# A change to a kernel

A Trainium2 kernel in raw Bass. Each change is traced through the code before it is run; then its result is given, and at the end why.

## The inputs

The reference program's inputs, by name, type and shape:

~~~text
L0_attn_x: float32 [1, 2048, 128]
L0_attn_w: float32 [128]
L0_attn_u: float32 [128]
L0_attn_rk: float32 [128]
L0_attn_rv: float32 [128]
L0_attn_rr: float32 [128]
L0_attn_crk: float32 [128]
L0_attn_crr: float32 [128]
L0_attn_Wk: float32 [128, 128]
L0_attn_Wv: float32 [128, 128]
L0_attn_Wr: float32 [128, 128]
L0_attn_Wck: float32 [512, 128]
L0_attn_Wcv: float32 [128, 512]
L0_attn_Wcr: float32 [128, 128]
L0_attn_ln1_g: float32 [128]
L0_attn_ln1_b: float32 [128]
L0_attn_ln2_g: float32 [128]
L0_attn_ln2_b: float32 [128]
L0_ffn_Wqkv: float32 [6, 128, 3072]
L0_ffn_q_scale: float32 [6, 64]
L0_ffn_k_scale: float32 [6, 64]
L0_ffn_Wo: float32 [6, 1024, 128]
L0_ffn_ln_g: float32 [6, 128]
L0_ffn_ln_b: float32 [6, 128]
L0_ffn_W1: float32 [6, 128, 682]
L0_ffn_b1: float32 [6, 682]
L0_ffn_W2: float32 [6, 341, 128]
L0_ffn_b2: float32 [6, 128]
L1_attn_Wk: float32 [32, 128]
L1_attn_Wv: float32 [32, 128]
L1_attn_Wq: float32 [32, 128]
L1_attn_Wo: float32 [128, 32]
L1_attn_ckw: float32 [32, 4]
L1_attn_ckb: float32 [32]
L1_attn_cvw: float32 [32, 4]
L1_attn_cvb: float32 [32]
L1_attn_cqw: float32 [32, 4]
L1_attn_cqb: float32 [32]
L1_attn_mW1: float32 [32, 32]
L1_attn_mW2: float32 [32, 32]
L1_attn_aW: float32 [32, 128]
L1_attn_ab: float32 [32]
L1_attn_eW: float32 [32, 128]
L1_attn_eb: float32 [32]
L1_attn_tW: float32 [32, 128]
L1_attn_tb: float32 [32]
L1_attn_norm_g: float32 [128]
L1_attn_gW: float32 [128, 128]
L1_attn_gb: float32 [128]
L1_ffn_W1: float32 [128, 512]
L1_ffn_b1: float32 [512]
L1_ffn_A1: float32 [3, 128, 8]
L1_ffn_B1: float32 [3, 8, 512]
L1_ffn_R1: float32 [128, 3]
L1_ffn_W2: float32 [512, 128]
L1_ffn_b2: float32 [128]
L1_ffn_A2: float32 [3, 512, 8]
L1_ffn_B2: float32 [3, 8, 128]
L1_ffn_R2: float32 [512, 3]
L2_attn_w_qkv: float32 [128, 3072]
L2_attn_w_out: float32 [1024, 128]
L2_attn_b_out: float32 [128]
L2_ffn_fast_b: float32 [16, 16]
L2_ffn_w_fc: float32 [512, 128]
L2_ffn_w_proj: float32 [128, 512]
L2_ffn_u: float32 [512, 16]
L2_ffn_v: float32 [16, 128]
L2_ffn_gate: float32 []
L3_attn_qkv_w: float32 [384, 128]
L3_attn_qkv_b: float32 [384]
L3_attn_out_w: float32 [128, 128]
L3_attn_out_b: float32 [128]
L3_attn_decay_alpha: float32 [16]
L3_ffn_W1: float32 [512, 128]
L3_ffn_b1: float32 [512]
L3_ffn_W2: float32 [128, 512]
L3_ffn_b2: float32 [128]
~~~

## The kernel

This version passes the check below. Parts that the changes do not touch are left out, as marked.

~~~python
from contextlib import ExitStack
import numpy as np
import concourse.bass as bass
from concourse import mybir
ALU = mybir.AluOpType
ACT = mybir.ActivationFunctionType
AX = mybir.AxisListType
F32 = mybir.dt.float32
BF16 = mybir.dt.bfloat16
P = 128
T = 2048
CH = 512
# ... lines 13 to 39 left out
def program(nc, d, out, stages=(0, 1, 2, 3), branches="af"):
    with ExitStack() as ctx:
# ... lines 42 to 46 left out
        def S(name):
            if "_in" in name and name not in whole:
                whole[name] = ctx.enter_context(nc.semaphore(name))
            if name in whole:
                return whole[name]
            mine = named.setdefault(scope["branch"], {})
            if name not in mine:
                mine[name] = SHARED[len(mine)]
            return mine[name]
        def sb(name, shape, dt=F32):
            return ctx.enter_context(nc.sbuf_tensor(name, shape, dt))
        PS = ctx.enter_context(nc.psum_tensor("banks", [P, 8, CH], F32))
# ... lines 59 to 64 left out
        arena = Arena(sb("arena", [P, ASIZE])[:, :], ASIZE)
# ... lines 66 to 81 left out
        def store_act(act):
            for c in range(NCH):
                act.wait_ge(S("y_turned"), c + 1)
                nc.scalar.activation(xtok[:, 4 * c:4 * c + 4].rearrange("p a b -> p (a b)"), PS[:, c], ACT.Copy).then_inc(S("y_ready"), 1)
# ... lines 86 to 140 left out
        arena.at = NORM_END
# ... lines 142 to 202 left out
        def lf_load_scales(sp, l):
            sp.dma_start(lf_qsk, d["lf_qsk"][l].broadcast_to([P, 4 * DH])).then_inc(S("lf_qs_in"), 16)
# ... lines 205 to 267 left out
        arena.at = LF_EARLY
# ... lines 269 to 277 left out
        arena.at = LF_LATE
# ... lines 279 to 298 left out
        def rw_pe(pe):
# ... lines 300 to 320 left out
            def key(c):
# ... lines 322 to 384 left out
            key(0)
            value(0)
            receptance(0)
            key(1)
            receptance(1)
            key(2)
# ... lines 391 to 394 left out
            key(3)
# ... lines 396 to 440 left out
        def rw_act(act):
            def tables(name):
                nc.scalar.preload_act_table_set(name)
            def load(c):
                act.wait_ge(S("x_turned"), c + 1)
                nc.scalar.activation(ck(xT, c), PS[:, c], ACT.Copy).then_inc(S("xT_ready"), 1)
# ... lines 447 to 595 left out
        def rw_dve(dve):
# ... lines 597 to 614 left out
            def top(c):
                dve.wait_ge(S("rw_k"), c + 1)
                st(nc.vector.tensor_tensor_scan(sh(rw_M, c), PS[:, BK], v("w").broadcast_to([P, CH]), rw_M[:, c * CH:c * CH + 1], ALU.max, ALU.add))
# ... lines 618 to 962 left out
        def lf_act(act):
            def block_in(n, l):
# ... lines 965 to 969 left out
                nc.scalar.activation(lf_xb[0:DH, n % 4], lf_y[0:DH, 1 + t * P:1 + (t + 1) * P], ACT.Copy).then_inc(S("lf_xb"), 1)
                nc.scalar.activation(lf_xb[DH:P, n % 4], lf_y[DH:P, t * P:(t + 1) * P], ACT.Copy).then_inc(S("lf_xb"), 1)
# ... lines 972 to 986 left out
            def keep_q(n, l):
                if n >= 2:
                    act.wait_ge(S("lf_s"), l * NB + (n - 1))
                for j in range(2):
                    act.wait_ge(S("lf_tq"), l * 2 * NB + (2 * n + j + 1))
                    nc.scalar.activation(lf_qT[n % 2][:, 4 * j:4 * j + 4].rearrange("p a b -> p (a b)"), PS[:, 6 + j], ACT.Copy, scale=8.0).then_inc(S("lf_qT"), 1)
            def keep_k(n, l):
                act.wait_ge(S("lf_tk"), l * NB + (n + 1))
                k = PS[:, 4:6].rearrange("p a (b c) -> p (a b) c", c=P)
                nc.scalar.activation(lf_kT[n % 2][:, :, WIN:WIN + P], k, ACT.Copy)
                nc.scalar.activation(lf_kT[(n + 1) % 2][:, :, 0:WIN], k[:, :, P - WIN:P], ACT.Copy, scale=lf_one[:, 0:1]).then_inc(S("lf_kT"), 1)
            def keep_v(n, l):
# ... lines 999 to 1005 left out
                nc.scalar.activation(lf_V[n % 4], PS[:, 6:8].rearrange("p a b -> p (a b)"), ACT.Copy).then_inc(S("lf_v"), 1)
# ... lines 1007 to 1010 left out
            def keep_o(n, l):
# ... lines 1012 to 1014 left out
                nc.scalar.activation(lf_OT[n % 2].rearrange("p a (w q) -> p w a q", q=2 * WIN), PS[:, 0:2].rearrange("p w (a q) -> p w a q", q=2 * WIN),
                                     ACT.Copy).then_inc(S("lf_ot"), 1)
            def shifted(c, l):
# ... lines 1018 to 1021 left out
                nc.scalar.activation(lf_xc[0:DH], ck(lf_y2[:, 1:T + 1], f)[0:DH], ACT.Copy).then_inc(S("lf_xs"), 1)
                nc.scalar.activation(lf_xc[DH:P], ck(lf_y2, f)[DH:P], ACT.Copy).then_inc(S("lf_xs"), 1)
# ... lines 1024 to 1080 left out
        def lf_dve(dve):
# ... lines 1082 to 1104 left out
            def scale(n, l):
# ... lines 1106 to 1108 left out
                nc.vector.tensor_tensor(lf_qn.rearrange("p (a b) -> p a b", b=DH), PS[:, 0:4].rearrange("p a (h e) -> p (a h) e", e=DH),
                                        lf_ri.unsqueeze(2).broadcast_to([P, 2 * HEADS, DH]), ALU.mult).then_inc(S("lf_qn"), 1)
            def table(n, l):
# ... lines 1112 to 1115 left out
                for j, x in enumerate("qk"):
                    nc.vector.tensor_tensor(ck(lf_ra[:, n % 2], j, INNER).rearrange("p (h e) -> p h e", e=DH), ck(lf_qn, j, INNER).rearrange("p (h e) -> p h e", e=DH),
                                            lf_tb[:, n % 2, 2 * j * DH:(2 * j + 1) * DH].unsqueeze(1).broadcast_to([P, HEADS, DH]), ALU.mult).then_inc(S("lf_ra" + x), 1)
            def soft(n, l):
# ... lines 1120 to 1123 left out
                nc.vector.tensor_tensor(lf_E, s, lf_st[:, 0].unsqueeze(2).broadcast_to([P, HEADS, 2 * WIN]), ALU.subtract).then_inc(S("lf_sub"), 1)
# ... lines 1125 to 1129 left out
            def probs(n, l):
                dve.wait_ge(S("lf_rsum"), l * NB + (n + 1))
                nc.vector.tensor_tensor(lf_E2.rearrange("p (s h) k -> p h s k", s=2), lf_E.rearrange("p h (s k) -> p h s k", s=2),
                                        lf_st[:, 1].unsqueeze(2).unsqueeze(3).broadcast_to([P, HEADS, 2, WIN]), ALU.mult).then_inc(S("lf_prob"), 1)
# ... lines 1134 to 1196 left out
        def lf_pool(pool):
# ... lines 1198 to 1205 left out
            def rotate(n, l):
# ... lines 1207 to 1212 left out
                for j, x in enumerate("qk"):
# ... lines 1214 to 1217 left out
                    for e in range(2):
                        nc.gpsimd.tensor_tensor(r[:, :, e * H2:(e + 1) * H2], q[:, j, :, (1 - e) * H2:(2 - e) * H2],
                                                s[:, j, 1, e * H2:(e + 1) * H2].unsqueeze(1).broadcast_to([P, HEADS, H2]), ALU.mult).then_inc(S("lf_rb"), 1)
# ... lines 1221 to 1228 left out
        arena.at = 2 * NORM_END
# ... lines 1230 to 1250 left out
        def tf_early_sp(L):
            def f(sp):
# ... lines 1253 to 1255 left out
                if L == 2:
# ... lines 1257 to 1259 left out
                    sp.dma_start(tf_gate, d["tf2_gate"].broadcast_to([P, 1])).then_inc(S(n + "w_in"), 16)
# ... lines 1261 to 1307 left out
        def tf_fast_act(act):
            act.wait_ge(S("tf2_fv"), 1)
            nc.scalar.activation(tf_fv[0:16], PS[0:16, 0, 0:P], ACT.Copy).then_inc(S("tf2_fv_kept"), 1)
            act.wait_ge(S("tf2_uv"), 1)
            nc.scalar.activation(tf_uv.rearrange("p a b -> p (a b)"), PS[:, 1], ACT.Copy, scale=tf_gate).then_inc(S("tf2_uv_kept"), 1)
        def tf_turned_act(act, L):
            for j, t in enumerate((tf_inT, tf_outT)):
                act.wait_ge(S(f"tf{L}_turned"), j + 1)
                nc.scalar.activation(t.rearrange("p a b -> p (a b)"), PS[:, 2 + j], ACT.Copy).then_inc(S(f"tf{L}_wT"), 1)
# ... lines 1317 to 1331 left out
        def tf_early_dve(dve, L):
# ... lines 1333 to 1342 left out
            else:
                dve.wait_ge(S(n + "mean"), 1)
                st(nc.vector.tensor_reduce(tf_sum[:, 0:1], PS[:, 0, 0:HT], AX.X, ALU.add))
                st(nc.vector.tensor_scalar(tf_scale[:, 0:HT], tf_sum[:, 0:1].broadcast_to([P, HT]), 1 / (HT * P), 1e-8, ALU.mult, ALU.max))
# ... lines 1347 to 1583 left out
        def at_act(act):
# ... lines 1585 to 1591 left out
            def turned(l, i):
# ... lines 1593 to 1596 left out
                nc.scalar.activation(at_PT[x][:, :, 4 * b:4 * b + n, t % 2 * P + at_D:(t % 2 + 1) * P],
                                     PS[:, 5, 0:n * P].rearrange("p (h a b) -> p h a b", h=2, b=at_D), ACT.Copy).then_inc(S("at_ptB"), 1)
            def inverse(l, q):
# ... lines 1600 to 1602 left out
                nc.scalar.activation(at_R, PS[:, 7], ACT.Copy).then_inc(S("at_rk"), 1)
            def made(l, c, i):
                take(at_made(c, i), l * 24 + (12 * (c // 8 + 1) + at_made(c, i) + 1), (c // 8 + 1) % 2)
            def take(u, n, p, bank=7):
# ... lines 1607 to 1610 left out
                if j == 0:
                    nc.scalar.activation(ck(at_q[p], g), PS[:, bank], ACT.Copy, scale=at_w[:, 3 * P:3 * P + 1]).then_inc(S("at_q"), 1)
                else:
                    nc.scalar.activation(at_V[p][:, 4 * g:4 * g + 4].rearrange("p a b -> p (a b)"), PS[:, bank], ACT.Copy).then_inc(S("at_v"), 1)
# ... lines 1615 to 1716 left out
        def at_pool(pool):
            def widen(l, q):
# ... lines 1719 to 1722 left out
                nc.gpsimd.tensor_copy(at_rw.rearrange("p (a b) -> p a b", b=at_D), at_rx.rearrange("p a b -> p (a b)").unsqueeze(2).broadcast_to([P, 8, at_D])).then_inc(S("at_wide"), 1)
# ... lines 1724 to 1729 left out
        arena.at = NORM_END
        MD, MC = 32, 64
        NM = T // MC
# ... lines 1733 to 1735 left out
        tt_T = [arena.f32(4 * MD) for _ in range(2)]
        tt_woT = arena.f32(P)
        tt_gw = arena.f32(P)
        tt_L = arena.f32_3(NM, 6 * MD)
        tt_vt = arena.f32_3(NM, MD)
        tt_R = arena.f32_3(NM, MC)
        tt_RR = arena.f32_3(NM, MC)
# ... lines 1743 to 1745 left out
        tt_H = [arena.f32(MC) for _ in range(2)]
# ... lines 1747 to 1749 left out
        tt_dpf = arena.f32(MC)
        tt_n = arena.f32(4)
        tt_hq = arena.f32(MC)
        tt_m2 = arena.f32(MC)
        tt_vf = arena.f32(T)
        tt_nth = arena.f32_3(8, NCH)
        tt_ec, tt_ec2 = arena.f32_3(NM, 2), arena.f32_3(NM, 2)
        tt_k2 = arena.f32(NM)
# ... lines 1758 to 1782 left out
        row_v, lo, tok = slice(0, 32), slice(32, 64), slice(64, 128)
        key, hi, top = slice(0, 64), slice(64, 96), slice(96, 128)
        NC8 = CH // MC
        s0, rest, end = slice(0, 1), slice(1, MC), slice(MC - 1, MC)
        def part(buf, rows, c):
            return ck(buf, c)[rows].rearrange("p (n t) -> p n t", t=MC)
        def of(c):
            return slice(NC8 * c, NC8 * (c + 1))
        def one(buf, rows, n):
            return buf[rows, n * MC:(n + 1) * MC]
        def tt_sp(sp):
# ... lines 1794 to 1798 left out
            sp.dma_start(tt_T[0][key], d["tt_st"]).then_inc(S("tt_w_in"), 16)
# ... lines 1800 to 1804 left out
            for c in range(NCH):
                sp.wait_ge(S("tt_decay"), c + 1)
                for b in range(1, 3):
                    sp.dma_start(tt_L[key, of(c), 2 * MD * b:2 * MD * (b + 1)], tt_L[key, of(c), 0:2 * MD]).then_inc(S("tt_decay_in"), 16)
            at_early_sp(sp)
        def tt_rounds(eng, grad, ret):
            for n in range(NM):
                grad(n, n % 2, (lambda j: ret(n - 1, (n - 1) % 2, j)) if n else None)
        def tt_pe(pe):
# ... lines 1814 to 1822 left out
            def tokens(c, bank, first, last):
# ... lines 1824 to 1829 left out
                for i in range(first, last):
                    m = nc.tensor.matmul(PS[tok, bank, i * MC:(i + 1) * MC], part(tt_c, key, c)[:, i], ident[key, 0:64], start=True, stop=True)
                m.then_inc(S("tt_turned"), last - first)
            def rates(bank):
                pe.wait_ge(S("tt_theta"), 1)
                for i in range(NC8):
                    m = nc.tensor.matmul(PS[key, bank, NCH * i:NCH * (i + 1)], tt_th[:, i * MC:(i + 1) * MC], tt_mask[:, P:P + NCH], start=True, stop=True)
                m.then_inc(S("tt_rates"), 1)
            def key_query(c, bank, first, last):
# ... lines 1839 to 1841 left out
                for i in range(first, last):
                    m = nc.tensor.matmul(PS[tok, bank, i * MC:(i + 1) * MC], part(tt_c, lo, c)[:, i], part(tt_q0, lo, c)[:, i], start=True, stop=True)
# ... lines 1844 to 1877 left out
            projected(3)
            pe.wait_ge(S("tt_xp"), 2)
            tokens(0, 1, 0, 8)
            pe.wait_ge(S("tt_th"), 1)
            pe.wait_ge(S("mo_ar_in"), 16)
            for t in range(NB):
                m = nc.tensor.matmul(PS[:, 4, t * EZ:(t + 1) * EZ], ck(xn, t, P), mo_ar1, start=True, stop=True)
            m.then_inc(S("mo_z"), 1)
            pe.wait_ge(S("tt_th"), 2)
            mean(1, 5)
            pe.wait_ge(S("tt_th"), 3)
            key_query(0, 6, 0, 8)
            pe.wait_ge(S("tt_th"), NCH)
            mean(2, 7)
            pe.wait_ge(S("tt_xpd"), 2)
            rates(2)
            def hidden(q, m):
                u = 4 * q + m
                b = 4 + 2 * (u % 2)
                if u < 2:
                    pe.wait_ge(S("mo_zT"), NCH)
                else:
                    pe.wait_ge(S("mo_relu"), u - 1)
                    pe.wait_ge(S("mo_relud"), u - 1)
                for i in range(2):
                    nc.tensor.matmul(PS[:, b + i], mo_w1[:, m], ck(xn, 2 * q + i), start=True, stop=False, skip_group_check=True)
                for i in range(2):
                    o = 64 * i
                    nc.tensor.matmul(PS[:, b + i], mo_bm1[o:o + 32, m], mo_zT0[o:o + 32, q], start=False, stop=True, skip_group_check=True).then_inc(S("mo_hid"), 1)
            def second(c):
                pe.wait_ge(S("mo_relud" if c % 2 else "mo_relu"), 4 * (c // 2) + 4)
                if c < 2:
                    pe.wait_ge(S("tt_ogated"), NCH)
                else:
                    pe.wait_ge(S("mo_zg"), 2)
                    pe.wait_ge(S("mo_zT"), NCH + 2)
                for m in range(4):
                    nc.tensor.matmul(PS[32 * m:32 * m + 32, c % 2], mo_ar2[:, m], mo_h[c][:, m], start=True, stop=True).then_inc(S("mo_zm"), 1)
            def back(q):
                pe.wait_ge(S("mo_zp"), 2 * q + 2)
                for i in range(8):
                    t = nc.tensor.matmul(PS[:, 0, i * 32:(i + 1) * 32], mo_zp[:, i // 4, i % 4 * P:(i % 4 + 1) * P], mo_stack, start=True, stop=True)
                t.then_inc(S("mo_z"), 1)
            def turn(q):
                pe.wait_ge(S("mo_zg"), q + 2)
                for i in range(8):
                    o = 64 * (i // 4)
                    t = nc.tensor.matmul(PS[o:o + 32, 1, i % 4 * P:(i % 4 + 1) * P], mo_zg[:, i], ident, start=True, stop=True)
                    if i % 4 == 3:
                        t.then_inc(S("mo_tz"), 1)
            def base(c, bank):
                for m in range(4):
                    t = nc.tensor.matmul(PS[:, bank], mo_w2[:, m], mo_h[c][:, m], start=(m == 0), stop=False, skip_group_check=True)
            def mend(c, bank):
                o = 64 * (c % 2)
                pe.wait_ge(S("mo_zT"), NCH + c + 1)
                nc.tensor.matmul(PS[:, bank], mo_bm2[o:o + 32], mo_zT[o:o + 32], start=False, stop=True, skip_group_check=True).then_inc(S("mo_out"), 1)
            def grad(n, p, ret):
                c, s, h = n // NC8, tt_T[p], tt_H[p]
                if n:
                    pe.wait_ge(S("tt_w1"), n)
                else:
                    pe.wait_ge(S("tt_aa"), 1)
                nc.tensor.matmul(PS[lo, 0, 0:MC], s[lo, 0:32], one(tt_c, lo, n), start=True, stop=True).then_inc(S("tt_zf"), 1)
                nc.tensor.matmul(PS[tok, 0, 0:32], one(tt_c, lo, n), s[lo, 0:32], start=True, stop=True).then_inc(S("tt_zt"), 1)
                if n == 0:
                    pe.wait_ge(S("tt_kts"), 1)
                    pe.wait_ge(S("tt_vt"), 1)
                if n:
                    pe.wait_ge(S("tt_w2"), n)
# ... lines 1948 to 1965 stand in the diff
                    pe.wait_ge(S("tt_decay_in"), 32 * (c + 1))
                L = tt_L[:, n]
                pe.wait_ge(S("tt_cl"), n + 1)
                nc.tensor.matmul(PS[key, 6, 0:32], L[:, 0:64], s[:, 0:32], start=True, stop=True).then_inc(S("tt_u1"), 1)
                pe.wait_ge(S("tt_hs"), n + 1)
# ... lines 1971 to 1976 stand in the diff
                    if n % NC8 == 0:
                        pe.wait_ge(S("tt_read"), n // NC8 + 1)
                        pe.wait_ge(S("tt_wq"), n // NC8 + 1)
                    pe.wait_ge(S("tt_cl"), n + 1)
                    if n:
                        pe.wait_ge(S("tt_ret"), n)
                    nc.tensor.matmul(PS[key, 3, 0:MC], s[:, 0:64], tt_R[:, n], start=True, stop=True).then_inc(S("tt_rz"), 1)
                if j == 1:
                    pe.wait_ge(S("tt_rh"), n + 1)
                    nc.tensor.matmul(PS[tok, 3, 64:128], tt_H[p][lo], tt_hq[lo], start=True, stop=True).then_inc(S("tt_rkh"), 1)
                if j == 2:
                    pe.wait_ge(S("tt_rm"), n + 1)
                    nc.tensor.matmul(PS[lo, 3, 128:192], s[:, 64:96], tt_m2, start=True, stop=True).then_inc(S("tt_rout"), 1)
            tt_rounds(pe, grad, ret)
            ret(NM - 1, 1, 0)
            pe.wait_ge(S("mo_w_in"), 16 * 8)
            hidden(0, 0)
            ret(NM - 1, 1, 1)
            hidden(0, 1)
            ret(NM - 1, 1, 2)
            hidden(0, 2)
            pe.wait_ge(S("tt_ret"), NM)
            for c in range(NCH):
                nc.tensor.matmul(PS[:, c], tt_woT[lo], ck(tt_ret, c)[lo], start=True, stop=True).then_inc(S("tt_o"), 1)
            hidden(0, 3)
            for c in range(NCH):
                pe.wait_ge(S("tt_osq"), c + 1)
                pe.wait_ge(S("tt_okept"), c + 1)
                nc.tensor.matmul(PS[:, c], avg, ck(tt_osq, c), start=True, stop=True).then_inc(S("tt_oms"), 1)
            hidden(1, 0)
            for c in range(NCH):
                gates(c)
            hidden(1, 1)
            second(0)
            second(1)
            back(0)
            base(0, 2)
            hidden(1, 2)
            base(1, 3)
            turn(0)
            hidden(1, 3)
            mend(0, 2)
            mend(1, 3)
            second(2)
            second(3)
            base(2, 4)
            back(1)
            base(3, 5)
            turn(1)
            mend(2, 4)
            mend(3, 5)
        def tt_act(act):
            gb = tt_cw[0:96, 5:6]
            def inputs(c):
                act.wait_ge(S("tt_kvq"), c + 1)
                nc.scalar.activation(ck(tt_xp[:, 3:T + 3], c), PS[:, c], ACT.Copy).then_inc(S("tt_xp"), 1)
            def sigmoids(c):
                act.wait_ge(S("tt_gates"), c + 1)
                nc.scalar.activation(ck(tt_gate, c)[0:64], PS[0:64, 4 + c], ACT.Sigmoid, bias=gb[0:64]).then_inc(S("tt_sig"), 1)
            def thetas(c):
                nc.scalar.activation(tt_th[32 * c:32 * c + 32], PS[hi, 4 + c], ACT.Identity, bias=gb[hi]).then_inc(S("tt_th"), 1)
            def of_bank(rows, bank):
                return PS[rows, bank].rearrange("p (n t) -> p n t", t=MC)
            def keep_e(c, bank):
                act.wait_ge(S("tt_me"), c + 1)
                act.wait_ge(S("tt_delta_in"), 16)
                act.wait_ge(S("tt_set"), 5)
                nc.scalar.activation(part(tt_e, key, c)[:, :, rest], of_bank(key, bank)[:, :, rest], ACT.Identity, bias=0.05)
                nc.scalar.activation(part(tt_e, hi, c)[:, :, rest], of_bank(row_v, bank)[:, :, rest], ACT.Identity, bias=0.05)
                nc.scalar.activation(part(tt_X, hi, c)[:, :, s0], of_bank(row_v, bank)[:, :, s0], ACT.Identity, bias=0.05).then_inc(S("tt_ee"), 1)
            def keep_a(c, bank):
                nc.scalar.activation(part(tt_X, top, c)[:, :, s0], of_bank(top, bank)[:, :, s0], ACT.Identity, scale=-1.0, bias=1.0)
                nc.scalar.activation(part(tt_a, tok, c)[:, :, rest], of_bank(tok, bank)[:, :, rest], ACT.Identity, scale=-1.0, bias=1.0)
                nc.scalar.activation(part(tt_a, key, c)[:, :, rest], of_bank(tok, bank)[:, :, rest], ACT.Identity, scale=-1.0, bias=1.0).then_inc(S("tt_aa"), 1)
            def queries(c):
                act.wait_ge(S("tt_conv"), c + 1)
                nc.scalar.activation(ck(tt_q0, c)[lo], ck(tt_c, c)[hi], ACT.Copy).then_inc(S("tt_q0"), 1)
                nc.scalar.activation(ck(tt_vf, c)[lo], ck(tt_c, c)[row_v], ACT.Copy).then_inc(S("tt_vf"), 1)
            def keep_tokens(c, bank):
# ... lines 2056 to 2058 left out
                z = of_bank(tok, bank)
                nc.scalar.activation(tt_kk[tok], z[:, :, 32:64], ACT.Square).then_inc(S("tt_kk"), 1)
                nc.scalar.activation(tt_vt[tok, of(c)], z[:, :, 0:32], ACT.Copy).then_inc(S("tt_vt"), 1)
            def rows_ab(c):
                act.wait_ge(S("tt_scan"), 2 * c + 2)
                nc.scalar.activation(tt_RR[key, of(c)], part(tt_Y, tok, c), ACT.Copy).then_inc(S("tt_rows"), 1)
            def experts_turned(c):
                act.wait_ge(S("mo_tz"), 4 * c + 4)
                o = slice(64 * (c % 2), 64 * (c % 2) + 32)
                nc.scalar.activation(mo_zT0[o, c // 2], PS[32 * c:32 * c + 32, 4], ACT.Copy).then_inc(S("mo_zT"), 1)
# ... lines 2069 to 2085 left out
            act.wait_ge(S("tt_w_in"), 16 * 4)
            nc.scalar.preload_act_table_set("sigmoid_and_others")
            inputs(0)
            sigmoids(0)
            inputs(1)
            sigmoids(1)
            thetas(0)
            keep_e(0, 0)
            keep_a(0, 0)
            thetas(1)
            for c in range(2, NCH):
                sigmoids(c)
                thetas(c)
            nc.scalar.preload_act_table_set(LN_EXP_SET)
            act.wait_ge(S("tt_th"), NCH)
            nc.scalar.activation(tt_spl, tt_th, ACT.Abs).then_inc(S("tt_sp"), 1)
            act.wait_ge(S("tt_sp"), 1)
            nc.scalar.activation(tt_spl, tt_spl, ACT.Exp, scale=-1.0).then_inc(S("tt_sp"), 1)
            act.wait_ge(S("tt_sp"), 2)
            nc.scalar.activation(tt_spl, tt_spl, ACT.Ln, bias=1.0).then_inc(S("tt_sp"), 1)
            keep_tokens(0, 1)
            act.wait_ge(S("mo_sub"), 1)
            nc.scalar.activation(mo_g0, mo_g0, ACT.Exp).then_inc(S("mo_exp"), 1)
            nc.scalar.preload_act_table_set("silu_and_others")
            def relu(q, m):
                u = 4 * q + m
                act.wait_ge(S("mo_hid"), 2 * u + 1)
                nc.scalar.activation(mo_h[2 * q][:, m], PS[:, 4 + 2 * (u % 2)], ACT.Relu, bias=mo_b1[:, m:m + 1]).then_inc(S("mo_relu"), 1)
            def keep(c):
                act.wait_ge(S("mo_zm"), 4 * c + 4)
                if c >= 2:
                    act.wait_ge(S("mo_z"), 2)
                nc.scalar.activation(mo_zp[:, c % 2], PS[:, c % 2], ACT.Copy).then_inc(S("mo_zp"), 1)
            def exps(q):
                act.wait_ge(S("mo_sub"), q + 2)
                nc.scalar.activation(mo_g, mo_g, ACT.Exp).then_inc(S("mo_exp"), 1)
            def turned(c):
                o = slice(64 * (c % 2), 64 * (c % 2) + 32)
                act.wait_ge(S("mo_tz"), NB + c + 1)
                if c >= 2:
                    act.wait_ge(S("mo_out"), c - 1)
                nc.scalar.activation(mo_zT[o], PS[o, 1], ACT.Copy).then_inc(S("mo_zT"), 1)
            def outs(c):
                act.wait_ge(S("tt_o"), c + 1)
                nc.scalar.activation(ck(tt_osq, c), PS[:, c], ACT.Square).then_inc(S("tt_osq"), 1)
                nc.scalar.activation(ck(tt_o, c), PS[:, c], ACT.Copy, scale=v("norm_g")).then_inc(S("tt_okept"), 1)
            def deviation(c):
                act.wait_ge(S("tt_oms"), c + 1)
                nc.scalar.activation(ck(tt_ors, c), PS[:, c], ACT.Ln, bias=tt_eps[:, 0:1]).then_inc(S("tt_oln"), 1)
                act.wait_ge(S("tt_oln"), c + 1)
                nc.scalar.activation(ck(tt_ors, c), ck(tt_ors, c), ACT.Exp, scale=-0.5).then_inc(S("tt_ostd"), 1)
            def scaled_keys(n, at, x, name):
                nc.scalar.activation(tt_L[tok, n, at:at + 32], x, ACT.Copy, scale=tt_ec2[tok, n, 0:1])
                nc.scalar.activation(tt_L[tok, n, at + 32:at + 64], x, ACT.Copy, scale=tt_ec2[tok, n, 1:2]).then_inc(S(name), 1)
            def grad(n, p, ret):
                act.wait_ge(S("tt_zf"), n + 1)
                nc.scalar.activation(tt_H[p][lo], PS[lo, 0, 0:MC], ACT.Silu).then_inc(S("tt_hf"), 1)
                act.wait_ge(S("tt_zt"), n + 1)
                nc.scalar.activation(tt_Z[p][tok, 96:128], PS[tok, 0, 0:32], ACT.Silu).then_inc(S("tt_ht"), 1)
                nc.scalar.activation(tt_tanh[tok], PS[tok, 0, 0:32], ACT.Tanh, scale=0.5).then_inc(S("tt_tanh"), 1)
                act.wait_ge(S("tt_ht"), n + 1)
                nc.scalar.activation(tt_j[0][tok], tt_Z[p][tok, 96:128], ACT.Square, scale=2.0, accum_out=tt_n[tok, 0:1]).then_inc(S("tt_sq"), 1)
                if n % NC8 == 0:
                    act.wait_ge(S("tt_ec"), n // NC8 + 1)
                if n < NM - 1:
                    scaled_keys(n, 64, tt_Z[p][tok, 96:128], "tt_hs")
                if ret:
                    ret(0)
                if n < NM - 1:
# ... lines 2155 to 2166 stand in the diff
                    nc.scalar.activation(tt_hq[lo], PS[lo, 3, 0:MC], ACT.Silu).then_inc(S("tt_rh"), 1)
                    nc.scalar.activation(PS[key, 3, 64:128], PS[key, 3, 0:MC], ACT.Silu).then_inc(S("tt_rh2"), 1)
                else:
                    act.wait_ge(S("tt_rout"), n + 1)
                    nc.scalar.activation(one(tt_ret, lo, n), PS[lo, 3, 128:192], ACT.Copy).then_inc(S("tt_ret"), 1)
            tt_rounds(act, grad, ret)
            ret(NM - 1, 1, 0)
            relu(0, 0)
            ret(NM - 1, 1, 1)
            nc.scalar.preload_act_table_set(LN_EXP_SET)
            relu(0, 1)
            relu(0, 2)
            for c in range(NCH):
                outs(c)
            relu(0, 3)
            for c in range(NCH):
                deviation(c)
            relu(1, 0)
            keep(0)
            keep(1)
            relu(1, 1)
            exps(0)
            relu(1, 2)
            turned(0)
            turned(1)
            relu(1, 3)
            keep(2)
            keep(3)
            exps(1)
            turned(2)
            turned(3)
        def tt_dve(dve):
            st = Steps(dve, S("tt_step"))
            st(nc.vector.memset(tt_xp[:, 0:3], 0.0))
            nc.vector.memset(tt_eps, 1e-6).then_inc(S("tt_eps"), 1)
            dve.wait_ge(S("tt_w_in"), 16 * 4)
            def logits(z, g, st_, k):
                s = nc.vector.tensor_reduce(st_[:, 0], z[:, :, ER:EZ], AX.X, ALU.max)
                s.then_inc(S("mo_max"), 1)
                dve.wait_ge(S("mo_max"), k + 1)
                nc.vector.tensor_tensor(g, z[:, :, ER:EZ], st_[:, 0].unsqueeze(2).broadcast_to([P, st_.shape[2], EX]), ALU.subtract).then_inc(S("mo_sub"), 1)
            def weights(g, st_, k):
                dve.wait_ge(S("mo_exp"), k + 1)
                nc.vector.tensor_reduce(st_[:, 1], g, AX.X, ALU.add).then_inc(S("mo_sum"), 1)
                dve.wait_ge(S("mo_sum"), 2 * k + 1)
                nc.vector.reciprocal(st_[:, 1], st_[:, 1]).then_inc(S("mo_sum"), 1)
                dve.wait_ge(S("mo_sum"), 2 * k + 2)
                nc.vector.scalar_tensor_tensor(out=g, in0=g, scalar=1 / RK, in1=st_[:, 1].unsqueeze(2).broadcast_to([P, st_.shape[2], EX]), op0=ALU.mult, op1=ALU.mult).then_inc(S("mo_gate"), 1)
            def gated(z, g, zg, k):
                dve.wait_ge(S("mo_gate"), k + 1)
                dve.wait_ge(S("tt_set"), 9)
                for e in range(EX):
                    f = slice(e * RK, (e + 1) * RK)
                    t = nc.vector.tensor_tensor(zg[:, :, f], z[:, :, f], g[:, :, e:e + 1].broadcast_to([P, zg.shape[1], RK]), ALU.mult)
                t.then_inc(S("mo_zg"), 1)
            z0 = PS[:, 4, 0:NB * EZ].rearrange("p (t f) -> p t f", f=EZ)
            z1 = PS[:, 0, 0:2 * P].rearrange("p (t f) -> p t f", f=32)
            def route(q):
                dve.wait_ge(S("mo_z"), q + 2)
                logits(z1, mo_g, mo_st, q + 1)
                weights(mo_g, mo_st, q + 1)
                if q:
                    dve.wait_ge(S("mo_tz"), NB + 2)
                gated(z1, mo_g, mo_zg, q + 1)
            def added(c, bank):
                dve.wait_ge(S("mo_out"), c + 1)
                nc.vector.scalar_tensor_tensor(out=ck(xT, c), in0=PS[:, bank], scalar=v("l1b2"), in1=ck(xT, c), op0=ALU.add, op1=ALU.add).then_inc(S("x_ffn1"), 1)
            def relu(q, m):
                u = 4 * q + m
# ... lines 2236 to 2267 left out
            def decays(c):
                dve.wait_ge(S("tt_scan"), 2 * c + 2)
                dve.wait_ge(S("tt_set"), 6)
                nc.vector.tensor_tensor(tt_L[key, of(c), 32:64], mo_stack[tok].unsqueeze(1).broadcast_to([64, NC8, 32]), part(tt_Y, tok, c)[:, :, end].broadcast_to([64, NC8, 32]), ALU.mult)
                nc.vector.tensor_tensor(tt_L[row_v, of(c), 0:32], mo_stack[hi].unsqueeze(1).broadcast_to([32, NC8, 32]), part(tt_X, hi, c)[:, :, end].broadcast_to([32, NC8, 32]), ALU.mult).then_inc(S("tt_decay"), 1)
            def weighted(c):
                nc.vector.tensor_tensor(tt_R[key, of(c)], part(tt_c, tok, c), part(tt_Y, tok, c), ALU.mult).then_inc(S("tt_wq"), 1)
            def keep_rates():
                dve.wait_ge(S("tt_rates"), 1)
                nc.vector.tensor_copy(tt_nth[key], PS[key, 2, 0:NCH * NC8].rearrange("p (a b) -> p a b", b=NCH)).then_inc(S("tt_nth"), 1)
                dve.wait_ge(S("tt_nth"), 1)
            def ends(c):
                nth = tt_nth[key, :, c:c + 1]
                nc.vector.tensor_tensor(tt_ec[tok, of(c), 0:1], part(tt_X, key, c)[:, :, end], nth, ALU.mult)
                nc.vector.tensor_tensor(tt_ec[tok, of(c), 1:2], part(tt_Y, key, c)[:, :, end], nth, ALU.mult).then_inc(S("tt_ec1"), 1)
                dve.wait_ge(S("tt_ec1"), c + 1)
                nc.vector.tensor_scalar(tt_ec2[tok, of(c)], tt_ec[tok, of(c)], 2.0, None, ALU.mult).then_inc(S("tt_ec"), 1)
            def keys(c, bank):
                dve.wait_ge(S("tt_ec"), c + 1)
                dve.wait_ge(S("tt_vt"), c + 1)
                k = PS[tok, bank].rearrange("p (n f) -> p n f", f=MC)[:, :, 32:64]
                nc.vector.tensor_tensor(tt_L[tok, of(c), 0:64].rearrange("p n (b f) -> p n b f", b=2), k.unsqueeze(2).broadcast_to([64, NC8, 2, 32]),
                                        tt_ec[tok, of(c)].unsqueeze(3).broadcast_to([64, NC8, 2, 32]), ALU.mult).then_inc(S("tt_kts"), 1)
            def squares(c):
                dve.wait_ge(S("tt_kk"), c + 1)
                nc.vector.tensor_reduce(tt_k2[tok, of(c)], tt_kk[tok], AX.X, ALU.add).then_inc(S("tt_k2"), 1)
            def reads(c):
                nc.vector.scalar_tensor_tensor(out=tt_RR[tok, of(c)], in0=part(tt_Y, key, c), scalar=2.0, in1=tt_nth[key, :, c:c + 1].broadcast_to([64, NC8, MC]), op0=ALU.mult, op1=ALU.mult).then_inc(S("tt_rc"), 1)
            def mixed(c, bank):
                dve.wait_ge(S("tt_rc"), c + 1)
                dve.wait_ge(S("tt_kq"), NC8 * (c + 1))
                nc.vector.scalar_tensor_tensor(out=tt_R[tok, of(c)], in0=tt_RR[tok, of(c)], scalar=0.5, in1=PS[tok, bank].rearrange("p (n t) -> p n t", t=MC), op0=ALU.mult, op1=ALU.mult).then_inc(S("tt_read"), 1)
# ... lines 2300 to 2303 left out
                    gated(z0, mo_g0, mo_zg0, 0)
                if k == 0:
                    reads(c - 1)
                    mixed(c - 1, 6)
                if c < NCH:
                    if k == 1:
                        conv(c, 0)
                        conv(c, 1)
                    if k == 2:
                        conv(c, 2)
                        conv(c, 3)
                    if k == 3:
                        scan_x(c)
                    if k == 4:
                        scan_y(c)
                    if k == 5:
                        ends(c)
                        decays(c)
                    if k == 6:
                        keys(c, 5)
                        squares(c)
            def prepare_late(n):
                c, k = n // NC8 + 1, n % NC8
                if c < NCH and k == 5:
                    weighted(c)
            for j in range(4):
                conv(0, j)
            inputs(2)
            inputs(3)
            dve.wait_ge(S("tt_conv"), 1)
            dve.wait_ge(S("tt_aa"), 1)
            nc.vector.tensor_copy(ck(tt_q0, 0)[lo], ck(tt_c, 0)[hi]).then_inc(S("tt_q0"), 1)
            nc.vector.tensor_copy(ck(tt_vf, 0)[lo], ck(tt_c, 0)[row_v]).then_inc(S("tt_vf"), 1)
            scan_x(0)
            scan_y(0)
            decays(0)
            weighted(0)
            dve.wait_ge(S("tt_sp"), 3)
            nc.vector.scalar_tensor_tensor(out=tt_th, in0=tt_th, scalar=0.0, in1=tt_spl, op0=ALU.max, op1=ALU.add).then_inc(S("tt_theta"), 1)
            dve.wait_ge(S("mo_z"), 1)
            logits(z0, mo_g0, mo_st0, 0)
            keep_rates()
            ends(0)
            keys(0, 1)
            squares(0)
            def grad(n, p, ret):
                c, z = n // NC8, tt_Z[p]
                def twice(t):
                    return t.unsqueeze(1).broadcast_to([MC, 2, 32])
                def halves(t):
                    return t.rearrange("p (b f) -> p b f", b=2)
                prepare(n)
                dve.wait_ge(S("tt_tanh"), n + 1)
                if n:
                    dve.wait_ge(S("tt_dz"), n)
                nc.vector.scalar_tensor_tensor(out=tt_A[tok], in0=tt_tanh[tok], scalar=1.0, in1=z[tok, 96:128], op0=ALU.subtract, op1=ALU.mult).then_inc(S("tt_A"), 1)
                if n % NC8 == 0:
                    dve.wait_ge(S("tt_vf"), c + 1)
                dve.wait_ge(S("tt_pf"), n + 1)
                nc.vector.tensor_tensor(tt_dpf[lo], PS[lo, 1, 0:MC], one(tt_vf, lo, n), ALU.subtract).then_inc(S("tt_dpf"), 1)
                dve.wait_ge(S("tt_A"), n + 1)
                nc.vector.tensor_tensor(tt_B[tok], tt_tanh[tok], tt_A[tok], ALU.subtract).then_inc(S("tt_B"), 1)
                dve.wait_ge(S("tt_pt"), n + 1)
                nc.vector.tensor_tensor(z[tok, 64:96], PS[tok, 1, 0:32], tt_vt[tok, n], ALU.subtract).then_inc(S("tt_dpt"), 1)
                dve.wait_ge(S("tt_dpt"), n + 1)
                dve.wait_ge(S("tt_sq"), n + 1)
                nc.vector.tensor_tensor_reduce(tt_j[1][tok], z[tok, 64:96], z[tok, 64:96], tt_n[tok, 0:1], 1e-10, ALU.mult, ALU.add, tt_n[tok, 1:2]).then_inc(S("tt_n1"), 1)
                dve.wait_ge(S("tt_dh"), n + 1)
                dve.wait_ge(S("tt_B"), n + 1)
                nc.vector.scalar_tensor_tensor(out=halves(z[tok, 0:64]), in0=twice(tt_B[tok]), scalar=1.0, in1=twice(PS[tok, 2, 64:96]), op0=ALU.add, op1=ALU.mult).then_inc(S("tt_dz"), 1)
# ... lines 2374 to 2383 stand in the diff
                dve.wait_ge(S("tt_u1"), n + 1)
                nc.vector.tensor_copy(halves(tt_T[1 - p][key, 0:64]), twice(PS[key, 6, 0:32])).then_inc(S("tt_w1"), 1)
            def ret(n, p, j):
                if n % NC8 == 0:
                    dve.wait_ge(S("tt_rows"), n // NC8 + 1)
                dve.wait_ge(S("tt_rkh"), n + 1)
                dve.wait_ge(S("tt_rh2"), n + 1)
                nc.vector.tensor_tensor(tt_m2, tt_RR[:, n], PS[:, 3, 64:128], ALU.mult).then_inc(S("tt_rm"), 1)
            tt_rounds(dve, grad, ret)
            relu(0, 0)
            ret(NM - 1, 1, 1)
            relu(0, 1)
            relu(0, 2)
            relu(0, 3)
            relu(1, 0)
            for c in range(NCH):
                gate(c)
            for c in range(NCH):
                scaled(c)
            relu(1, 1)
            route(0)
            relu(1, 2)
            relu(1, 3)
            dve.wait_ge(S("x_attn1"), NCH)
            added(0, 2)
            added(1, 3)
            route(1)
            added(2, 4)
            added(3, 5)
        def tt_pool(pool):
            st = Steps(pool, S("tt_set"))
            st(nc.gpsimd.memset(tt_X[top], 0.0))
            pool.wait_ge(S("ln1_out"), NCH)
            for t in (tt_e, tt_a):
                for rows in (key, tok):
                    st(nc.gpsimd.memset(t[rows].rearrange("p (n t) -> p n t", t=MC)[:, :, s0], 0.0))
            st(nc.gpsimd.memset(tt_L[lo, :, 0:32], 0.0))
            st(nc.gpsimd.memset(tt_mhalf, -0.5))
            st(nc.gpsimd.memset(mo_zg0, 0.0))
            st(nc.gpsimd.memset(mo_zg, 0.0))
            def grad(n, p, ret):
                pool.wait_ge(S("tt_n2"), n + 1)
                if n:
                    pool.wait_ge(S("tt_cl"), n)
                nc.gpsimd.tensor_tensor(tt_n[tok, 3:4], tt_n[tok, 2:3], tt_mhalf[tok], ALU.pow).then_inc(S("tt_clip"), 1)
            tt_rounds(pool, grad, None)
        arena.at = NORM_END
        bi_H, bi_D, bi_G = 16, 8, NCH
        bi_R = bi_H // 2 * bi_G
        bi_QP, bi_KP = (0, 0, 0, 1, 1, 2), (0, 1, 2, 0, 1, 0)
        bi_v = [arena.f32(2 * NB * 32).rearrange("p (h t f) -> p h t f", h=2, t=NB) for _ in range(2)]
        bi_PT = [arena.f32(2 * CH) for _ in range(4)]
        bi_part = [arena.bf16(T) for _ in range(6)]
        bi_va = arena.f32(bi_H * NB * 32).rearrange("p (h t f) -> p h t f", h=bi_H, t=NB)
        bi_row = arena.f32(T)
        bi_part += [arena.bf16(T) for _ in range(3)]
        bi_alpha = arena.f32(bi_H + 1)
        bi_tmp = arena.f32(2 * (bi_H + 1)).rearrange("p (a b) -> p a b", a=2)
        bi_cut = arena.bf16(bi_H)
        bi_slope = arena.f32_3(8, 11)
        bi_a = [arena.f32(11) for _ in range(2)]
        bi_tri = arena.f32(6 * P)
        bi_trib = arena.bf16(4 * P)
        bi_aI = [arena.bf16(6 * P) for _ in range(2)]
        bi_offs = arena.f32(32)
        bi_si = [arena.f32(32).rearrange("p (a b) -> p a b", a=2) for _ in range(2)]
        bi_feat = arena.f32(3 * T)
        bi_q, bi_kl, bi_kr = ([bi_feat[:, (2 * x + p) * T // 2:(2 * x + p + 1) * T // 2].bitcast(BF16) for p in range(2)] for x in range(3))
        bi_wqk = arena.f32(2 * P)
# ... lines 2453 to 2733 left out
        def bi_early_act(act):
# ... lines 2735 to 2740 left out
            nc.scalar.activation(bi_idb, ident, ACT.Copy).then_inc(S("bi_idb"), 1)
            nc.scalar.activation(bi_trib, bi_tri[:, 0:4 * P], ACT.Copy).then_inc(S("bi_idb"), 1)
        def bi_act(act):
# ... lines 2744 to 2746 left out
            for t in range(NB):
                act.wait_ge(S("bi_vmm"), t + 1)
                nc.scalar.activation(bi_va[:, :, t], PS[:, t % 4].rearrange("p (h f) -> p h f", f=32), ACT.Copy).then_inc(S("bi_va"), 1)
# ... lines 2750 to 2752 left out
            def shift(r, j):
                p, G = bi_at(j)
                act.wait_ge(S("bi_sh"), r + 1)
                for h in range(2):
                    o = slice(64 * h + bi_own.start, 64 * h + bi_own.stop)
                    nc.scalar.activation(ck(bi_q[p], G)[o], PS[o, 2 * bi_slot("M", 13)], ACT.Copy).then_inc(S("bi_fr"), 1)
            def out_(r):
                act.wait_ge(S("bi_pv"), r * 8 + 8)
                act.wait_ge(S("bi_on"), 1 + r + 0)
                nc.scalar.activation(bi_ob, PS[:, 6], ACT.Copy).then_inc(S("bi_ok"), 1)
            def inverse(r):
                act.wait_ge(S("bi_iv"), r + 1)
                nc.scalar.activation(bi_rb, PS[:, 7], ACT.Copy).then_inc(S("bi_rk"), 1)
            def projected(r):
                act.wait_ge(S("bi_pj"), r + 1)
                act.wait_ge(S("bi_xa"), 1 + r + 0)
                nc.scalar.activation(bi_pb, PS[:, 7], ACT.Copy).then_inc(S("bi_x"), 1)
# ... lines 2770 to 2812 left out
        def bi_dve(dve):
# ... lines 2814 to 2816 left out
            def distances(n, p):
                dve.wait_ge(S("bi_sa"), n + 1)
                nc.vector.tensor_tensor(bi_si[p].rearrange("p a (s h) -> p (a s) h", h=2), bi_offs.rearrange("p (a h) -> p a h", h=2),
                                        bi_a[p][:, 6:8].unsqueeze(1).broadcast_to([P, 16, 2]), ALU.mult).then_inc(S("bi_sd"), 1)
# ... lines 2821 to 2894 left out
        def bi_pool(pool):
            def slopes(n, p):
                pool.wait_ge(S("bi_sa"), n + 1)
                for y in range(6):
                    m = nc.gpsimd.tensor_tensor(ck(bi_aI[p], y, P), ck(bi_tri, 4 + y % 2, P), bi_a[p][:, 8 + y // 2:9 + y // 2].broadcast_to([P, P]), ALU.mult)
                m.then_inc(S("bi_ai"), 1)
            def widen(r):
# ... lines 2902 to 2905 left out
                nc.gpsimd.tensor_copy(bi_sw.rearrange("p (a b) -> p a b", b=64), bi_sum.rearrange("p a b -> p (a b)").unsqueeze(2).broadcast_to([P, 8, 64])).then_inc(S("bi_wide"), 1)
# ... lines 2907 to 2915 left out
            def split(r, j):
# ... lines 2917 to 2923 left out
                zero = bi_zero.unsqueeze(1).broadcast_to([P, 2, 8])
# ... lines 2925 to 2927 left out
                nc.gpsimd.tensor_tensor(s4, bi_si[p][:, G % 2].rearrange("p (s a) -> p s a", s=2), bi_mx8.rearrange("p t h -> p (t h)").unsqueeze(1).broadcast_to([P, 2, 8]),
# ... lines 2929 to 3007 left out
def layout(**i):
# ... lines 3009 to 3090 left out
    o["at2_wo"] = np.concatenate([f["L2_attn_w_out"].reshape(8, P, P),
                                  np.broadcast_to(slope.reshape(8, 1, 2), (8, P, 2)).astype(np.float32)], 2)
# ... lines 3093 to 3103 left out
    o["at3_alpha"] = np.concatenate([np.broadcast_to(a[None], (P, 16)), np.concatenate([np.tile(a, 6), np.zeros(32, np.float32)])[:, None]], 1)
# ... lines 3105 to 3115 left out
    o["at3_off"] = np.broadcast_to(off, (P, 2, 2, 4, 2)).reshape(P, 32).astype(np.float32)
# ... lines 3117 to 3129 left out
~~~

## The check

Each version is built for the chip and then run in the instruction-level simulator with its race detector on. The run must end, and the outputs must be finite and agree with the reference within bounds. A version can fail by a data race, a semaphore race, a deadlock, NaN or inf, wrong values, a read of memory that it has not written, or a refusal by the build. The simulator fills memory that was never written with NaN and refuses most reads of bytes that still belong to an earlier tile. The race detector takes semaphore waits and drains, with what follows from them, as order. Queue order serves between TensorE's matmuls and transposes, except in the row-tile case below; on another engine it does not order a compute instruction's write after an earlier compute instruction's read, whatever the distance. It also counts as data races, when nothing orders them, two engines on one PSUM bank and 32-partition quadrant, reads included; two matmuls from different row tiles of one tiling mode into one bank and quadrant; and two Pool instructions in which different Q7 cores both read or both write the same 16 partitions, the cores being counted from each operand's start partition. A wait on an engine's compute instruction covers its earlier compute instructions. Most reads of SBUF or PSUM bytes last written under another tensor's name are refused, padding included.

## Change 1, to the kernel above

~~~diff
--- before.py
+++ after.py
@@ -1948,18 +1948,17 @@
                 pe.wait_ge(S("tt_hf"), n + 1)
                 nc.tensor.matmul(PS[lo, 1, 0:MC], s[lo, 64:96], h[lo], start=True, stop=True).then_inc(S("tt_pf"), 1)
                 nc.tensor.matmul(PS[tok, 1, 0:32], h[lo], s[lo, 64:96], start=True, stop=True).then_inc(S("tt_pt"), 1)
-                if ret:
-                    ret(0)
                 if n == 0:
                     pe.wait_ge(S("tt_nth"), 1)
                 pe.wait_ge(S("tt_dpf"), n + 1)
                 nc.tensor.matmul(PS[tok, 2, 64:96], tt_dpf[lo], s[lo, 96:128], start=True, stop=True).then_inc(S("tt_dh"), 1)
                 if ret:
-                    ret(1)
+                    ret(0)
                 prepare(n)
                 if ret:
+                    ret(1)
+                if n == NM - 1:
                     ret(2)
-                if n == NM - 1:
                     return
                 if n % NC8 == 0:
                     pe.wait_ge(S("tt_kts"), c + 1)
@@ -1971,6 +1970,8 @@
                 nc.tensor.matmul(PS[key, 2, 0:32], L[:, 64:128], s[:, 64:96], start=True, stop=True)
                 pe.wait_ge(S("tt_dps"), n + 1)
                 nc.tensor.matmul(PS[key, 2, 32:64], L[:, 128:192], s[:, 96:128], start=True, stop=True).then_inc(S("tt_u2"), 1)
+                if ret:
+                    ret(2)
             def ret(n, p, j):
                 s = tt_T[p]
                 if j == 0:
@@ -2155,12 +2156,11 @@
                     act.wait_ge(S("tt_dpt"), n + 1)
                     scaled_keys(n, 128, tt_Z[p][tok, 64:96], "tt_dps")
                 prepare(n)
+                if n < NM - 1:
+                    act.wait_ge(S("tt_u2"), n + 1)
+                    nc.scalar.activation(tt_T[1 - p][key, 64:128], PS[key, 2, 0:64], ACT.Copy).then_inc(S("tt_w2"), 1)
                 if ret:
                     ret(1)
-                if n == NM - 1:
-                    return
-                act.wait_ge(S("tt_u2"), n + 1)
-                nc.scalar.activation(tt_T[1 - p][key, 64:128], PS[key, 2, 0:64], ACT.Copy).then_inc(S("tt_w2"), 1)
             def ret(n, p, j):
                 if j == 0:
                     act.wait_ge(S("tt_rz"), n + 1)
@@ -2374,10 +2374,10 @@
                 dve.wait_ge(S("tt_dz"), n + 1)
                 dve.wait_ge(S("tt_n1"), n + 1)
                 nc.vector.tensor_tensor_reduce(tt_j[2][tok], z[tok, 0:32], z[tok, 0:32], tt_k2[tok, n:n + 1], tt_n[tok, 1:2], ALU.mult, ALU.add, tt_n[tok, 2:3]).then_inc(S("tt_n2"), 1)
+                dve.wait_ge(S("tt_clip"), n + 1)
+                nc.vector.scalar_tensor_tensor(out=tt_T[p][tok], in0=tt_n[tok, 3:4].broadcast_to([MC, 128]), scalar=0.1, in1=z[tok], op0=ALU.min, op1=ALU.mult).then_inc(S("tt_cl"), 1)
                 if ret:
                     ret(1)
-                dve.wait_ge(S("tt_clip"), n + 1)
-                nc.vector.scalar_tensor_tensor(out=tt_T[p][tok], in0=tt_n[tok, 3:4].broadcast_to([MC, 128]), scalar=0.1, in1=z[tok], op0=ALU.min, op1=ALU.mult).then_inc(S("tt_cl"), 1)
                 if n == NM - 1:
                     return
                 prepare_late(n)
~~~

### Trace

1. Hunks, in order.
   - PE `grad`, first hunk: `ret(0)` moves from before `dh` to after it. `ret(1)` moves after `prepare(n)`. `ret(2)` stays at that point only for n = NM-1 = 31. These touch bank 3, `tt_T`, `tt_R`, `tt_H`, `tt_hq`, `tt_m2`, and `tt_rz`/`tt_rkh`/`tt_rout`.
   - PE `grad`, second hunk: for the other trips `ret(2)` now follows the `tt_u2` matmul (bank 2).
   - ACT `grad`: the `tt_w2` copy into `tt_T[1 - p][key, 64:128]` moves ahead of `ret(1)`, which waits on `tt_rout`.
   - DVE `grad`: the `tt_cl` write of `tt_T[p][tok]` moves ahead of `ret(1)` (`tt_rm`).

2. Control flow. NM = 2048/64 = 32, and `tt_rounds` passes None at n = 0, so each `if ret` skips there. At n = 31 the bare `ret(2)` has a callable, and the return keeps the later one from running. Trips 1 to 30 issue one `ret(2)` at the end. Each part of each `ret` is issued once, so the semaphore totals are unchanged.

3. Does PE `ret(0)` after `dh` block anything? At n = 1 it waits `tt_cl` >= 1, produced in trip 0, and skips the `tt_ret` wait because its own index is 0. At n = 17 it waits `tt_cl` >= 17 and `tt_ret` >= 16. The latter is ACT's `ret(1)` of trip 16, fed by `rout` at the end of PE's trip 16. That is earlier in PE's queue, so nothing later is needed. The `tt_dpf` wait before `dh` needs `tt_pf` and the DVE steps up to it, none of which wait on ret(n-1).

4. Is there a cycle around `rm`? DVE now does `tt_n2`, waits `tt_clip`, writes `tt_cl`, then waits `tt_rkh` and `tt_rh2`. Pool's clip needs only `tt_n2` and an older `tt_cl`. PE reaches `rkh` after `tt_rh`, from ACT's `ret(0)`, which needs only `rz`. PE's `u1` needs `tt_cl` n+1, now given before `ret(1)`; `u2` needs `tt_dps`, which ACT issues before its wait on `u2`. Then `rout` needs `rm`. ACT's `ret(1)` needs `rout`, and by then it has passed `u2`. At n = 31, `rout` needs `rm`, which comes after `cl`; the chain ends. No printed cycle; `prepare` is left out.

5. Does the earlier `cl` write overwrite something still read? It writes `tt_T[p][tok]`. The last older reader of that buffer is ret(n-2), whose `rout` PE issued at the end of trip n-1, before `dh` of trip n. The DVE has waited `tt_dh` >= n+1, and a wait on an engine's compute instruction covers its earlier compute instructions. That closes. Ret(n-1) reads the other buffer.

6. Does `w1` overwrite a read by ret(n-1)? It writes `tt_T[1-p][key, 0:64]`, and `rz` reads `s[:, 0:64]` with s = `tt_T[(n-1)%2]`, the same buffer. PE issues `rz` before `u1`, and DVE waits `tt_u1` >= n+1. Closed.

7. Does `w2` overwrite a read by ret(n-1)? Take n = 1, p = 1. ACT waits `tt_u2` >= 2, then writes `tt_T[1 - p][key, 64:128]` = `tt_T[0][0:64, 64:128]`. PE's `ret(0, 0, 2)` runs `nc.tensor.matmul(PS[lo, 3, 128:192], s[:, 64:96], tt_m2, ...)` with s = `tt_T[0]`. The stationary operand spans all 128 partitions, so rows 0:64, columns 64:96 are both read and overwritten.
   PE now issues this matmul after the `u2` matmul and it first waits `tt_rm` >= 1. The `u2` count therefore says nothing about it.

8. Could another wait order the pair? Before the write, ACT has waited `tt_rz` (its `ret(0)`), `tt_dpt` and `tt_u2`, all posted by work preceding `rout`. Its `tt_rout` wait is in `ret(1)`, now after the write. In the other direction, `rout` waits `tt_rm`; the DVE's waits before it are `tt_rows` (where ret's index is a multiple of 8), `tt_rkh`, `tt_rh2` and the `cl` chain, none following `tt_w2` of this trip. Before the change `ret(2)` preceded `u2` in PE's queue, which gave the order. It recurs at every n from 1 to 30: at n = 2, `ret(1,1,2)` reads `tt_T[1]` while ACT writes `tt_T[1]`.

9. Remaining places: bank 3. `rout` writes partitions 32:64 after `rm`, whose DVE read of bank 3 is complete and whose wait on `tt_rh2` covers ACT's read and write there. The next `rz` waits `tt_ret`, ACT's read of the result. Bank 2: the next `dh` is in the tok quadrants, and the next `u2` follows the `tt_w2` wait of the next trip. These close.

10. Weighing: no deadlock shows. The certain fault is the unordered write of `tt_T[1-p][key, 64:96]` against `rout`'s read from trip 1 on. It may also give the old output the updated weights, but the detector meets the missing order first. Forecast: a data race in SBUF.

Verdict before the run: it fails with a data race (chance of passing: 4 in 100).

### Result

The version failed with a data race.

~~~text
RaceCondition: Single-core race (core 0)
WRITE(arena) without proper synchronization with prior op READ(arena) which is PE instruction #16362, but this WRITE is only synchronized with PE instructions through #16361.
Prior Instruction I-7518 :  PE Matmult wait:S[shared42]>=1 out=[dt.float32@banks_set+132736:[[4096, 32], [1, 64]]] in=[dt.float32@arena_set+25134:[[46400, 128], [1, 64]], dt.float32@arena_set+6570:[[46400, 128], [1, 32]]] start_tensor_calc=True stop_tensor_calc=True tile_size=(128, 32) tile_position=(0, 32)  update:S[shared43]++1
Current Instruction I-20705 : ACT Activation wait:S[shared34]>=2 out=[dt.float32@arena_set+6570:[[46400, 64], [1, 64]]] in=[dt.float32@banks_set+1024:[[4096, 64], [1, 64]], 0, 1, 0] func=ActivationFunctionType.Copy  update:S[shared36]++1
Prior Instruction Traceback:
  File
~~~

## Trying a fix

Steps 7 and 8 found it: `rout` is PE #16362, reading arena offset 6570; the ACT `w2` copy writes there, its `shared34`>=2 covering only #16361, `u2`. The repair must put `rout` before the counted `u2` matmul; that costs no new wait and leaves `w2` ahead of `ret(1)`.

~~~diff
--- before.py
+++ after.py
@@ -1969,8 +1969,8 @@
                 pe.wait_ge(S("tt_hs"), n + 1)
                 nc.tensor.matmul(PS[key, 2, 0:32], L[:, 64:128], s[:, 64:96], start=True, stop=True)
+                if ret:
+                    ret(2)
                 pe.wait_ge(S("tt_dps"), n + 1)
                 nc.tensor.matmul(PS[key, 2, 32:64], L[:, 128:192], s[:, 96:128], start=True, stop=True).then_inc(S("tt_u2"), 1)
-                if ret:
-                    ret(2)
             def ret(n, p, j):
                 s = tt_T[p]
~~~

The `tt_u2` wait now covers `rout`, so the copy follows its read of the old weights. Counts and space stay the same. `rout` needs `tt_rm`, which the DVE posts after `cl`, `rkh` and `rh2`; none needs this trip's `u2`, so no cycle appears. Bank 2 holds two separate column groups and `rout` uses bank 3. The remaining risk is a second race in the left-out `prepare` lines, which seems small. Chance of passing: 88 in 100.

The patched version passed the check.

The run confirms that `rout` ahead of the last `u2` matmul cures the race without a deadlock; the patched version was not run on a chip. "The repair must put `rout` before the counted `u2` matmul" is false: an ACT wait for `tt_rout` >= n before the copy would also serve. The patch gives up `ret(2)` behind both bank 2 matmuls, so the last now also waits for `tt_rm`. The other moves were not tested alone.

## Why change 1 failed

A wait on a count posted by a PE matmul covers that matmul and the earlier ones in PE's queue, never a later one. Before the change these lines were protected twice: `ret(2)` preceded `tt_u2` in PE's queue, and ACT's `ret(1)`, with its `tt_rout` wait, preceded the copy.

A chip is exposed too: the Trainium skill's architecture page says engines run in parallel unless a semaphore orders them, and the matmul can sit waiting on `tt_rm` while ACT overwrites its weights. How often it would is not run.

The trace in hindsight. The forecast was right. Step 7 decided it, with the pair that the message prints, and step 8 ruled out other orderings; both hold. Step 4 left `prepare` open because its body is left out. The patched version keeps most of the reordering and ends, which settles that those moves give no deadlock in the simulator. The data harm that step 10 called possible is not run.

To carry over. When a read is moved behind the instruction whose semaphore a writer on another engine waits on, check whether that count still covers the read, and whether the writer's other wait has moved behind the write.
